# A change to a kernel

A Trainium2 kernel in raw Bass. Each change is traced through the code before it is run; then its result is given, and at the end why.

## The inputs

From the reference program:

~~~python
kernel_name = 'mk_vit_tower_d1_tok_img768_r4_505d01'
~~~

The reference program's inputs, by name, type and shape:

~~~text
x: float32 [32, 3, 96, 96]
L0_tok_stem_w: float32 [96, 3, 4, 4]
L0_tok_stem_b: float32 [96]
L0_tok_bn1_g: float32 [96]
L0_tok_bn1_b: float32 [96]
L0_tok_bn1_m: float32 [96]
L0_tok_bn1_v: float32 [96]
L0_tok_off_w: float32 [32, 96, 4, 4]
L0_tok_off_b: float32 [32]
L0_tok_dcn_w: float32 [192, 96, 4, 4]
L0_tok_dcn_b: float32 [192]
L0_tok_bn2_g: float32 [192]
L0_tok_bn2_b: float32 [192]
L0_tok_bn2_m: float32 [192]
L0_tok_bn2_v: float32 [192]
L0_attn_W_qkv: float32 [192, 576]
L0_attn_W_proj: float32 [192, 192]
L0_attn_b_proj: float32 [192]
L0_attn_gamma: float32 [192]
L0_attn_beta: float32 [192]
L0_attn_random_features: float32 [64, 16]
L0_ffn_Wg: float32 [3, 192]
L0_ffn_W1: float32 [3, 192, 768]
L0_ffn_b1: float32 [3, 768]
L0_ffn_W2: float32 [3, 768, 192]
L0_ffn_b2: float32 [3, 192]
~~~

## The kernel

This version passes the check below. Parts that the changes do not touch are left out, as marked.

~~~python
from contextlib import ExitStack
import numpy as np
import concourse.bass as bass
from concourse import mybir
F32 = mybir.dt.float32
I32 = mybir.dt.int32
ALU = mybir.AluOpType
ACT = mybir.ActivationFunctionType
AX = mybir.AxisListType
IMAGES, CIN, SIDE = 32, 3, 96
STRIDE = 4
C1, C2 = 96, 192
GRID = SIDE // STRIDE
OUT_SIDE = GRID // STRIDE
STEM_K = CIN * STRIDE * STRIDE
STEM_ROWS = 64 + STEM_K
TOK_IMG = OUT_SIDE * OUT_SIDE
TAPS = STRIDE * STRIDE
GROUP = 8
GROUPS = IMAGES // GROUP
SUB = GROUP // 2
ROWS = SUB * GRID
TOK = GROUP * TOK_IMG
SUBTOK = TOK // 2
COLS = TOK * TAPS // 128
FULL = TOK // 128
REST = TOK - 128 * FULL
BATCH = 4
BATCHES = COLS // BATCH
SLOTS = 5
CHUNKS = BATCH * C1 // 128
QUADS = TAPS // BATCH
CELL = 4 * C1
PIXEL = 2 * C1
PAD = GRID
HEADS, DH, M = 12, 16, 64
PAIRS = HEADS // 2
VW = DH + 1
EXPERTS, FF = 3, 768
FCH = FF // 128
TILES = ((0, 108), (108, 108), (216, 72))
TT = 108
ROWTILES = ((0, 128), (128, 128), (256, 32))
SPREAD = 128 * (FULL + 1)
ADDS = ((0, 0), (0, 1), (0, 2), (1, 2), (1, 1), (1, 0), (2, 2), (2, 0), (2, 1))
WIDE = 128
PART = C2 - WIDE
SLOPE = 0.01
EPS = 1e-5
def tables():
# ... lines 51 to 55 left out
    py, px = tok % TOK_IMG // OUT_SIDE, tok % OUT_SIDE
# ... lines 57 to 65 left out
    spread_tok = np.concatenate([np.arange(TOK), np.tile(np.arange(128 * FULL, TOK), QUADS - 1)])
    spread = spread_tok[None, :] // TOK_IMG == np.arange(GROUP)[:, None]
    f = np.float32
    return {
        "ident": np.eye(128, dtype=f),
        "point": point.reshape(128, 2 * COLS).astype(f),
# ... lines 72 to 78 left out
def build(nc, a, out):
    a = dict(a)
    w = {n.split("_", 2)[2] if n.startswith("L0_") else n: ap for n, ap in a.items()}
    table = nc.dram_tensor("cells", (PAD + GROUP * GRID * GRID, PIXEL), F32, kind="Internal").ap()
    out_rows = out.rearrange("b t c -> (b t) c")
    with ExitStack() as ctx:
        def sb(name, shape, dt=F32):
            return ctx.enter_context(nc.sbuf_tensor(name, shape, dt))
        def sem(name):
            return ctx.enter_context(nc.semaphore(name))
# ... lines 89 to 138 left out
        QP_END = 3 * HEADS * M + PAIRS * TOK
# ... lines 140 to 174 left out
        HALF = GRID * C1
# ... lines 176 to 182 left out
        ps = [ctx.enter_context(nc.psum_tensor(f"bank{i}", [128, 512], F32)) for i in range(8)]
# ... lines 184 to 191 left out
        stem_mm, bn_evac, bn_odd, h_ready = sem("stem_mm"), sem("bn_evac"), sem("bn_odd"), sem("h_ready")
        ht_mm, ht_even, ht_odd, h_stored = sem("ht_mm"), sem("ht_even"), sem("ht_odd"), [sem("h_stored0"), sem("h_stored1")]
        off_mm, part_ready, off_tok = sem("off_mm"), sem("part_ready"), sem("off_tok")
        idx_chain, idx_ready = sem("idx_chain"), sem("idx_ready")
        gathered = [sem(f"gathered{i}") for i in range(SLOTS)]
        first_corner, comb_chain, combined = sem("first_corner"), sem("comb_chain"), sem("combined")
        samp_mm, samp_evac = sem("samp_mm"), sem("samp_evac")
        parts_evac, rest_mm = sem("parts_evac"), sem("rest_mm")
        y_folded, y_rest = sem("y_folded"), sem("y_rest")
        dcn_mm, z_evac, h2_ready = sem("dcn_mm"), sem("z_evac"), sem("h2_ready")
        ones_ready, ld_img = sem("ones_ready"), sem("ld_img")
        dcn_scaled, w_dcn_mm, w_dcn_evac = sem("dcn_scaled"), sem("w_dcn_mm"), sem("w_dcn_evac")
        ln_chain, xn_ready = sem("ln_chain"), sem("xn_ready")
        t2_mm, t2_evac = sem("t2_mm"), sem("t2_evac")
        qk_mm, q_copied, q_squared = sem("qk_mm"), sem("q_copied"), sem("q_squared")
        v_mm, v_evac = sem("v_mm"), sem("v_evac")
        feat_mm, exp_done = sem("feat_mm"), sem("exp_done")
        kv_mm, kv_lo, kv_hi = sem("kv_mm"), sem("kv_lo"), sem("kv_hi")
        o_first = sem("o_first")
        out_mm, o_chain, o_evac, xa_ready = sem("out_mm"), sem("o_chain"), sem("o_evac"), sem("xa_ready")
        t3_mm, t3_evac = sem("t3_mm"), sem("t3_evac")
        proj_mm, ln2_chain, xf_ready = sem("proj_mm"), sem("ln2_chain"), sem("xf_ready")
        t4_mm, t4_evac = sem("t4_mm"), sem("t4_evac")
        rt_mm, rt_copied, logit_mm = sem("rt_mm"), sem("rt_copied"), sem("logit_mm")
        chosen_ready, spread_mm, gates_ready = sem("chosen_ready"), sem("spread_mm"), sem("gates_ready")
        gate_chain, logit_chain, logit_ready, prob_half = sem("gate_chain"), sem("logit_chain"), sem("logit_ready"), sem("prob_half")
        up_mm, gelu_done, down_mm, y_added = sem("up_mm"), sem("gelu_done"), sem("down_mm"), sem("y_added")
        y_biased, stored = sem("y_biased"), sem("stored")
        edges, table_in = sem("edges"), sem("table_in")
        pool_turns, dve_turns = sem("pool_turns"), sem("dve_turns")
        IN_SBUF = 2
        def running(k):
            if k < IN_SBUF:
                return acc[:, k % 3, :, :, :]
            return ps[k % 2][:, 0:CHUNKS * 128].rearrange("p (i j c) -> p i j c", i=CHUNKS, j=BATCH)
        def ring_slot(k):
            return (k + 3) % SLOTS
        def slot_done(g, k):
            per = [ring_slot(i) for i in range(BATCHES)]
            return 16 * BATCH * (g * per.count(ring_slot(k)) + per[:k + 1].count(ring_slot(k)))
        EARLY = 3
        HALF_CELLS = PAD + (SUB * GRID - 1) * GRID
        DOWN_PLACES = (((7, 0), (4, 0), (4, 256)), ((7, 256), (4, 0), (4, 256)), ((7, 0), (4, 0), (6, 0)))
        def tile_of(k):
            return k // QUADS
        def tokens_out(t):
            return ps[3][:, C2 * t:C2 * (t + 1)] if t < FULL else ps[2][0:REST, 256:256 + C2]
        def down_out(e, t):
            bank, first = DOWN_PLACES[e][t]
            return ps[bank][:, first:first + C2]
        def lower(i):
            return slice(PART * i, PART * (i + 1))
        def up_bank(g, n):
            return ps[(5, 6, 0, 1)[n % 4]] if g == GROUPS - 1 else ps[5 + n % 2]
        def up_free(g, n):
            back = 4 if g == GROUPS - 1 else 2
            return n - back + 1
        def stem_bank(g, n):
            banks = ((2, 3, 4, 7), (4, 7), (7, 4, 3, 2), (0, 1, 2, 3))[g]
            return ps[banks[n % len(banks)]]
        def row_bank(g, u):
            return ps[u % (4 if g == 0 else 2)]
        def bn_done(g, n):
            return (n + 1) // 2 if g == 0 else 6 + 12 * (g - 1) + n
        def alone(g, s):
            return g in (1, 2) and s == 0
        def later(g):
            return g > 0
        class Chain:
            def __init__(self, eng, s, g, per, n=0):
                self.eng, self.s, self.g, self.per, self.n = eng, s, g, per, n
            def add(self, ins):
                self.n += 1
                ins.then_inc(self.s, 1)
                return self.n
            def wait(self, n=None):
                self.eng.wait_ge(self.s, self.g * self.per + (self.n if n is None else n))
            def link(self, ins):
                self.add(ins)
                self.wait()
            def end(self):
                assert self.n == self.per, (self.n, self.per)
        def steps(step):
            for g in range(GROUPS):
                step(g, g > 0, g < GROUPS - 1)
        block = ctx.enter_context(nc.Block())
        @block.sync
        def _(sp):
            def load_images(g, s):
                second = (g, s) == (0, 1)
                if later(g):
                    sp.wait_ge(x_ready, 1 if (g, s) == (1, 0) else 2 * g + s)
                for b in range(SUB):
                    img = w["x"][bass.ds(g * GROUP + (SUB * s + b), 1)]
                    sp.dma_start((xs_second if second else xs)[GRID * b:GRID * (b + 1), :, :].rearrange("y (c k) x -> y c (k x)", c=CIN),
                                 img.rearrange("n c (y k) x -> (n y) c (k x)", k=STRIDE)).then_inc(x_second if second else x_in, 16)
            def store_cells(g):
                if later(g):
                    for k in range(SLOTS - 1, BATCHES):
                        sp.wait_ge(gathered[ring_slot(k)], slot_done(g - 1, k))
                for s in range(2):
                    sp.wait_ge(ht_even, 6 * g + 3 * (s + 1))
                    sp.wait_ge(ht_odd, 6 * g + 3 * (s + 1))
                    for slot in range(2):
                        first = PAD + s * SUB * GRID * GRID - slot * GRID
                        dst = table[first:first + ROWS * GRID, slot * C1:(slot + 1) * C1]
                        sp.dma_start(dst.rearrange("(p x) c -> p x c", p=ROWS), ht[:, s, :, :]).then_inc(h_stored[s], 16)
            def store_out(g):
                sp.wait_ge(y_added, 9 * (g + 1))
                for t, (t0, n) in enumerate(ROWTILES):
                    if t == FULL:
                        sp.wait_ge(y_rest, g + 1)
                    sp.dma_start(out_rows[bass.ds(g * TOK + t0, n), :], y[0:n, t, :]).then_inc(stored, 16)
            sp.sem_inc(stored, 1)
            for first in (0, 64):
                sp.dma_start(stem_nat[:, first:first + STEM_K], w["stem_w"].rearrange("o c k l -> o (c k l)")).then_inc(ld_stem, 16)
            sp.dma_start(ident[:, :], w["ident"]).then_inc(ld_stem, 16)
            load_images(0, 0)
            load_images(0, 1)
            sp.dma_start(off_nat, w["off_w"].rearrange("o c k l -> o (c k l)")).then_inc(ld_small, 16)
            sp.dma_start(point[:, :], w["point"]).then_inc(ld_small, 16)
            sp.dma_start(rowbase[:, :], w["row"]).then_inc(ld_small, 16)
# ... lines 314 to 351 left out
            def step(g, has_last, has_next):
                if g == 2:
                    load_images(3, 0)
                    load_images(3, 1)
                if has_next:
                    store_cells(g + 1)
                if g == 0:
                    load_images(2, 0)
                    load_images(2, 1)
                if has_last:
                    store_out(g - 1)
# ... lines 363 to 366 left out
        def _(pool):
# ... lines 368 to 371 left out
            def rearrange_rows(g, s):
                if later(g):
                    pool.wait_ge(xt_mm, 6 * g + 3 * s - 3)
                second = (g, s) == (0, 1)
# ... lines 376 to 385 left out
            def pause(g, k):
                if g == 0 and k >= 2:
                    pool.wait_ge(first_corner, k - 1)
                elif g == 0:
                    return
                elif k == 1:
                    pool.wait_ge(v_evac, 3 * g)
# ... lines 393 to 398 left out
            def gather(g):
                pool.wait_ge(idx_ready, 2 * g + 1)
                pool.wait_ge(h_stored[0], 32 * (g + 1))
                for k in range(BATCHES):
                    pause(g, k)
                    if g == 1 and k == EARLY:
                        rearrange_rows(2, 0)
                    if g == 1 and k == SLOTS:
                        rearrange_rows(2, 1)
                    if k == EARLY:
                        pool.wait_ge(h_stored[1], 32 * (g + 1))
                    if k >= SLOTS:
                        pool.wait_ge(combined, BATCH * (BATCHES * g + (k - SLOTS + 1)))
                    elif later(g):
                        last = max(i for i in range(BATCHES) if ring_slot(i) == ring_slot(k))
                        pool.wait_ge(combined, BATCH * (BATCHES * (g - 1) + last + 1))
                    pool.sem_inc(pool_turns, 1)
                    for j in range(BATCH):
                        col = BATCH * k + j
                        pool.indirect_dma_start(
                            ring[:, ring_slot(k), j, :], None, table[0:HALF_CELLS, :] if k < EARLY else table,
                            bass.IndirectOffsetOnAxis(ap=cell[:, col:col + 1], axis=0)).then_inc(gathered[ring_slot(k)], 16)
            for s in range(2):
                rearrange_rows(0, s)
            for s in range(2):
                rearrange_rows(1, s)
            pool.wait_ge(edges, 32)
            pool.wait_ge(nat_mm, 1)
            pool.wait_ge(x_ready, 2)
            gather(0)
            def step(g, has_last, has_next):
                if g == 2:
                    rearrange_rows(3, 0)
                    rearrange_rows(3, 1)
                if has_next:
                    gather(g + 1)
            steps(step)
        @block.tensor
        def _(pe):
            def stem_x(g, s, first=0, last=3):
                pe.wait_ge(x_ready, 2 * g + s + 1)
                for j in range(first, last):
                    u = 3 * s + j
                    if u >= 2:
                        pe.wait_ge(xt_evac, 6 * g + (u - 1))
                    for i in range(4):
                        mm = pe.transpose(ps[5 + u % 2][0:STEM_ROWS, ROWS * i:ROWS * (i + 1)], xr[:, s, 4 * j + i, :],
                                          ident[0:ROWS, 0:ROWS])
                    mm.then_inc(xt_mm, 1)
            def stem_products(g, s, first=0, last=6):
                for i in range(first, last):
                    n = 6 * s + i
                    pe.wait_ge(xt_evac, 6 * g + (3 * s + i // 2 + 1))
                    if n >= 4 and g == 0 and n % 2:
                        pe.wait_ge(bn_odd, (n - 3) // 2)
                    elif g == 1 and n >= 2:
                        pe.wait_ge(bn_evac, bn_done(g, n - 1))
                    elif n >= 4:
                        pe.wait_ge(bn_evac, bn_done(g, n - 3))
                    elif g == 1 and n == 0:
                        pe.wait_ge(idx_ready, 2)
                    elif g == 2 and n == 1:
                        pe.wait_ge(ln2_chain, 3)
                    elif g == 3 and n == 2:
                        pe.wait_ge(z_evac, 3 * g)
                    at = 64 * (i % 2)
                    pe.matmul(stem_bank(g, n)[0:C1, 0:4 * ROWS], w_stem[at:at + STEM_K, :],
                              xt[at:at + STEM_K, 4 * (i // 2):4 * (i // 2) + 4, :], start=True, stop=True).then_inc(stem_mm, 1)
            def stem_rows(g):
                for s in range(2):
                    for j in range(6):
                        u = 6 * s + j
                        pe.wait_ge(h_ready, 6 * g + (3 * s + j // 2 + 1))
                        if u < 2:
                            if later(g):
                                pe.wait_ge(combined, BATCH * BATCHES * g)
                        elif g == 0 and u < 4:
                            pe.wait_ge((bn_evac, bn_odd)[u % 2], 5)
                        elif g == 0:
                            pe.wait_ge((ht_even, ht_odd)[u % 2], u // 2 - 1)
                        else:
                            pe.wait_ge((ht_even, ht_odd)[u % 2], 6 * g + u // 2)
                        for i in range(4):
                            mm = pe.transpose(row_bank(g, u)[0:ROWS, C1 * i:C1 * (i + 1)], h[:, s, 4 * j + i, :],
                                              ident[0:C1, 0:C1])
                        mm.then_inc(ht_mm, 1)
                    if g == 0 and s == 0:
                        pe.wait_ge(nat_evac, 2)
                    if g >= 2 and s == 0:
                        pe.wait_ge(y_added, 9 * (g - 2) + 5)
                    for kw in range(STRIDE):
                        for kh in range(STRIDE):
                            rhs = bass.AP(h, s * GRID * ROWS + kw * ROWS + kh,
                                          [[2 * GRID * ROWS, C1], [STRIDE, SUB * OUT_SIDE], [STRIDE * ROWS, OUT_SIDE]])
                            mm = pe.matmul(ps[4][32 * kh:32 * kh + 32, SUBTOK * s:SUBTOK * (s + 1)],
                                           w_off[:, STRIDE * kh + kw, :], rhs,
                                           start=(kw == 0), stop=(kw == STRIDE - 1), skip_group_check=True)
                    mm.then_inc(off_mm, 1)
            def offsets_by_token(g):
                pe.wait_ge(part_ready, g + 1)
                for t in range(FULL):
                    pe.matmul(ps[4][:, TOK + 32 * t:TOK + 32 * t + 32], part[:, 128 * t:128 * t + 128],
                              fold[:, :].rearrange("p (j q x) -> p q j x", j=4, q=4),
                              start=True, stop=True, skip_group_check=True)
                for q in range(4):
                    mm = pe.matmul(ps[4][32 * q:32 * q + 32, TOK + 64:TOK + 72], part[:, 128 * FULL:TOK],
                                   fold[:, :].rearrange("p (j q x) -> p j q x", j=4, q=4)[:, :, q, :],
                                   start=True, stop=True, skip_group_check=True)
                mm.then_inc(off_tok, 1)
            def dcn_weights(u):
                if u == 0:
                    pe.wait_ge(dcn_scaled, 8)
                    pe.wait_ge(xt_evac, 6)
                    pe.wait_ge(nat_evac, 3)
                if u >= 3:
                    pe.wait_ge(w_dcn_evac, u - 2)
                for i in range(2):
                    n = 2 * u + i
                    for m in range(2):
                        mm = pe.transpose(ps[5 + u % 3][:, C2 * i + 96 * m:C2 * i + 96 * m + 96],
                                          dcn_perm[:, m, n // CHUNKS, 128 * (n % CHUNKS):128 * (n % CHUNKS) + 128], ident[0:96, 0:96])
                mm.then_inc(w_dcn_mm, 1)
            def dcn_bias():
                pe.wait_ge(w_dcn_evac, 4)
                pe.wait_ge(ones_ready, 1)
                for m in range(2):
                    mm = pe.transpose(ps[5][0:1, 96 * m:96 * m + 96], bn_bias[:, 1 + m:2 + m], ident[0:96, 0:96])
                mm.then_inc(w_dcn_mm, 1)
            def dcn_turn(g, k):
                n = BATCHES * g + k
                pe.wait_ge(combined, BATCH * (n + 1))
                if k >= 1:
                    pe.wait_ge(samp_evac, n)
                elif later(g):
                    pe.wait_ge(rt_copied, g)
                else:
                    pe.wait_ge(ht_even, 6)
                    pe.wait_ge(ht_odd, 6)
                for i in range(CHUNKS):
                    mm = pe.transpose(ps[2][:, 128 * i:128 * i + 128],
                                      acc[:, k % 3, i, :, :].rearrange("p j c -> p (j c)"), ident[:, :])
                mm.then_inc(samp_mm, 1)
            def dcn_products(g, k):
                n, t = BATCHES * g + k, tile_of(k)
                pe.wait_ge(samp_evac, n + 1)
                if k == 0 and later(g):
                    pe.wait_ge(logit_ready, g)
                if t < FULL:
                    for i in range(CHUNKS):
                        mm = pe.matmul(tokens_out(t), samp[:, n % 2, i, :], w_dcn[:, CHUNKS * (k % QUADS) + i, :],
                                       start=(k % QUADS == 0 and i == 0),
                                       stop=(k % QUADS == QUADS - 1 and i == CHUNKS - 1))
                else:
                    for i in range(CHUNKS):
# ... lines 553 to 557 left out
            def fold_tokens(g):
                pe.wait_ge(parts_evac, g + 1)
                pe.matmul(tokens_out(FULL), fold[:, :], xn[:, FULL, :], start=True, stop=True).then_inc(rest_mm, 1)
            def fold_experts(g):
                pe.wait_ge(y_added, 9 * (g + 1))
                pe.matmul(ps[7][0:REST, 256:256 + C2], fold[:, :], y_parts[:, :], start=True, stop=True).then_inc(y_folded, 1)
            def last_pieces(g, k):
# ... lines 565 to 577 left out
                elif k == 6:
                    up(g, 1, 1)
                elif k == 7 and g < GROUPS - 2:
                    up(g, 1, 2)
                elif k == 8 and g < GROUPS - 2:
                    down(g, 1, 2)
            def dcn(g, has_last, has_next):
                for k in range(BATCHES):
                    dcn_turn(g, k)
                    if has_last:
                        last_pieces(g - 1, k)
                    if g == 2 and k == BATCHES - 1:
                        stem_x(g + 1, 0, 0, 2)
                    if g == 0 and k < 6:
                        stem_x(1, k // 3, k % 3, k % 3 + 1)
                    dcn_products(g, k)
                    if g == 0 and k < 6:
                        stem_products(1, k // 3, 2 * (k % 3), 2 * (k % 3) + 2)
                if has_last and has_next:
                    down(g - 1, 1, 1)
                fold_tokens(g)
# ... lines 599 to 602 left out
            def channels(g, src, ready, s, tiles):
                for t, (t0, n) in enumerate(tiles):
                    pe.wait_ge(ready, 3 * g + t + 1)
                    for m, (first, last) in enumerate(((0, WIDE), (WIDE, C2))):
                        mm = pe.transpose(ps[m][0:last - first, t0:t0 + n], src[0:n, t, first:last], ident[0:n, 0:n])
                mm.then_inc(s, 1)
            def query_key(g, q, has_next):
                for n in (2 * q, 2 * q + 1):
                    if n >= 3:
                        pe.wait_ge(q_copied, 6 * g + (n - 2))
                        pe.wait_ge(q_squared, 6 * g + (n - 2))
                    elif has_next and n < 2:
                        pe.wait_ge(bn_evac, bn_done(g + 1, 12))
                    elif has_next:
# ... lines 617 to 626 left out
            def value(g, first, last):
                for t in range(first, last):
                    t0, n = TILES[t]
                    if t == 2:
                        pe.wait_ge(v_evac, 3 * g + 1)
                    pe.matmul(ps[t % 2][0:n, 0:C2], lnT[:, 0, t0:t0 + n], w_v[:, 0, :], start=True, stop=False)
                for t in range(first, last):
                    t0, n = TILES[t]
                    pe.matmul(ps[t % 2][0:n, 0:C2], lnT[lower(t % 2), 1, t0:t0 + n], w_v[lower(t % 2), 1, :],
                              start=False, stop=True).then_inc(v_mm, 1)
            def qkv(g, has_next):
                pe.wait_ge(t2_evac, 3 * g + 1)
                query_key(g, 0, has_next)
                value(g, 0, 2)
                query_key(g, 1, has_next)
                value(g, 2, 3)
                query_key(g, 2, has_next)
# ... lines 644 to 691 left out
            def project(g):
                pe.wait_ge(t3_evac, 3 * g + 1)
                for tiles in ((0, 1), (2,)):
                    for t in tiles:
                        t0, n = ROWTILES[t]
                        pe.matmul(ps[2 + t][0:n, 0:C2], lnT[:, 0, t0:t0 + n], w_proj[:, 0, :], start=True, stop=False)
                    pe.wait_ge(t3_evac, 3 * (g + 1))
                    for t in tiles:
                        t0, n = ROWTILES[t]
                        pe.matmul(ps[2 + t][0:n, 0:C2], lnT[lower(t % 2), 1, t0:t0 + n], w_proj[lower(t % 2), 1, :],
                                  start=False, stop=True).then_inc(proj_mm, 1)
            def route(g):
                for m in range(2):
                    for t, (t0, n) in enumerate(ROWTILES):
                        mm = pe.matmul(ps[2][0:96, GROUP * m:GROUP * (m + 1)], xf[0:n, t, 96 * m:96 * m + 96], img[0:n, t, :],
                                       start=(t == 0), stop=(t == 2))
                mm.then_inc(rt_mm, 1)
            def logits(g):
                pe.wait_ge(rt_copied, g + 1)
                for kt in range(2):
                    mm = pe.matmul(ps[3][0:GROUP, 0:EXPERTS], xbar[:, kt, :], w_gate[:, kt, :], start=(kt == 0), stop=(kt == 1))
                mm.then_inc(logit_mm, 1)
            def spread_gates(g):
                pe.wait_ge(chosen_ready, g + 1)
                for t in range(FULL + 1):
                    mm = pe.matmul(ps[4][:, 4 * t:4 * t + 3], spread[0:GROUP, 128 * t:128 * t + 128], chosen[:, :], start=True, stop=True)
                mm.then_inc(spread_mm, 1)
            def up_wide(g, e, q):
                for f in (2 * q, 2 * q + 1):
                    n = FCH * e + f
                    if n == 0:
                        pe.wait_ge(t4_evac, 3 * g + 1)
                    elif n == 1 and later(g):
                        pe.wait_ge(y_added, 9 * (g - 1) + 7)
                    elif up_free(g, n) > 0:
                        pe.wait_ge(gelu_done, 18 * g + up_free(g, n))
                    pe.matmul(up_bank(g, n)[:, 0:TOK], w_up[:, e, 128 * f:128 * f + 128], xfT[:, 0, :], start=True, stop=False)
            def up_rest(g, e, q):
                if e == 0 and q == 0:
                    pe.wait_ge(t4_evac, 3 * (g + 1))
                for i in range(2):
                    pe.matmul(up_bank(g, FCH * e + 2 * q + i)[:, 0:TOK], w_up_rest[lower(i), e, q, :], xfT[lower(i), 1, :],
                              start=False, stop=True).then_inc(up_mm, 1)
            def up(g, e, q):
                up_wide(g, e, q)
                up_rest(g, e, q)
            def down(g, e, t):
                t0, n = ROWTILES[t]
                pe.wait_ge(gelu_done, 18 * g + 6 * (e + 1))
                if e == 0 and t == 1:
                    pe.wait_ge(gates_ready, g + 1)
                if e == 0 and t == 0 and later(g):
                    pe.wait_ge(y_rest, g)
                if e == 1:
                    pe.wait_ge(y_added, 9 * g + 3)
                if e == 2 and t == 1:
                    pe.wait_ge(y_added, 9 * g + 5)
                for f in range(FCH):
# ... lines 750 to 792 left out
            def step(g, has_last, has_next):
# ... lines 794 to 810 left out
                if has_next:
                    stem_rows(g + 1)
                    pe.wait_ge(ht_even, 6 * (g + 2))
                    pe.wait_ge(ht_odd, 6 * (g + 2))
                channels(g, xn, xn_ready, t2_mm, ROWTILES)
                if has_next:
# ... lines 817 to 863 left out
        def _(act):
            def stem_xt(g, s=1):
                act.wait_ge(stem_mm, 12 * g + 6 * s)
                for j in range(3):
                    act.wait_ge(xt_mm, 6 * g + 3 * s + j + 1)
                    act.activation(xt[:, 4 * j:4 * j + 4, :], ps[5 + (3 * s + j) % 2][0:STEM_ROWS, 0:4 * ROWS],
                                   ACT.Copy).then_inc(xt_evac, 1)
            def stem_bn(g, s):
                if later(g):
                    act.wait_ge(off_mm, 2 * (g - 1) + (s + 1))
                for i in range(0, 6, 2 if g == 0 else 1):
                    n = 6 * s + i
                    act.wait_ge(stem_mm, 12 * g + n + 1)
                    first = 8 * (i // 2) + i % 2
                    act.activation(h[:, s, first:first + 7:2, :], stem_bank(g, n)[0:C1, 0:4 * ROWS], ACT.Identity,
                                   bias=bn_bias[:, 0:1], scale=bn_scale[:, 0:1]).then_inc(bn_evac, 1)
            def stem_ht(g):
                for s in range(2):
                    for j in range(0, 6, 1 if alone(g, s) else 2):
                        act.wait_ge(ht_mm, 12 * g + 6 * s + j + 1)
                        act.activation(ht[:, s, 4 * j:4 * j + 4, :], row_bank(g, 6 * s + j)[0:ROWS, 0:4 * C1],
                                       ACT.Copy).then_inc((ht_even, ht_odd)[j % 2], 1)
                        if g == 0:
                            scale_dcn(3 * s + j // 2)
            def stem_turned(i):
                act.wait_ge(stem_mm, 12 + 6 * (i // 3))
                act.wait_ge(xt_mm, 6 + i + 1)
                j = i % 3
                act.activation(xt[:, 4 * j:4 * j + 4, :], ps[5 + i % 2][0:STEM_ROWS, 0:4 * ROWS], ACT.Copy).then_inc(xt_evac, 1)
            def stem_scaled(i):
                half, j = i // 3, i % 3
                act.wait_ge(off_mm, half + 1)
                for n in (6 * half + 2 * j, 6 * half + 2 * j + 1):
                    act.wait_ge(stem_mm, 12 + n + 1)
                    first = 8 * j + n % 2
                    act.activation(h[:, half, first:first + 7:2, :], stem_bank(1, n)[0:C1, 0:4 * ROWS], ACT.Identity,
                                   bias=bn_bias[:, 0:1], scale=bn_scale[:, 0:1]).then_inc(bn_evac, 1)
            def first_corners(g, k):
                act.wait_ge(gathered[ring_slot(k)], slot_done(g, k))
                if k >= IN_SBUF + 2:
                    act.wait_ge(combined, BATCH * (BATCHES * g + k - 1))
                elif k >= IN_SBUF:
                    act.wait_ge(ht_odd, 6)
                elif later(g):
                    act.wait_ge(samp_mm, BATCHES * g)
                for j in range(BATCH):
                    ins = act.activation(running(k)[:, :, j, :], ring[:, ring_slot(k), j, 0:C1].rearrange("p (i c) -> p i c", c=32),
                                         ACT.Copy, scale=corner[:, BATCH * k + j, 0, 0:1])
                ins.then_inc(first_corner, 1)
            def samp_copy(g, k):
                n = BATCHES * g + k
                act.wait_ge(samp_mm, n + 1)
                if n >= 2:
                    act.wait_ge(dcn_mm, n - 1)
                act.activation(samp[:, n % 2, :, :], ps[2][:, 0:CHUNKS * 128].rearrange("p (i t) -> p i t", i=CHUNKS),
                               ACT.Copy).then_inc(samp_evac, 1)
            def scale_dcn(i):
                m, q = i // QUADS, i % QUADS
                act.wait_ge(ld_dcn, 16)
                src = dcn_nat[:, m, :].rearrange("o (i c j q) -> o q i j c", i=CHUNKS, c=32, j=BATCH)[:, q, :, :, :]
                act.activation(dcn_perm[:, m, q, :].rearrange("o (i j c) -> o i j c", i=CHUNKS, j=BATCH), src, ACT.Copy,
                               scale=bn_scale[:, 1 + m:2 + m]).then_inc(dcn_scaled, 1)
            def dcn_weights(u):
                act.wait_ge(w_dcn_mm, u + 1)
                act.activation(w_dcn[:, 2 * u:2 * u + 2, :], ps[5 + u % 3][:, 0:2 * C2].rearrange("p (n c) -> p n c", n=2),
                               ACT.Copy).then_inc(w_dcn_evac, 1)
            def combine_start(g):
                act.wait_ge(idx_ready, 2 * g + 2)
                for k in range(IN_SBUF):
                    first_corners(g, k)
            def last_pieces(g, k):
                if k == 0:
                    gelus(g, 0, 2, 2)
                elif k == 1:
                    gelus(g, 0, 4, 2)
                elif k == 3:
                    gelus(g, 1, 0, 2)
                elif k == 6:
                    gelus(g, 1, 2, 2)
                elif k == 7 and g < GROUPS - 2:
                    gelus(g, 1, 4, 2)
            def combine(g, has_last):
                if later(g):
                    act.wait_ge(out_mm, 6 * g)
                for k in range(IN_SBUF, IN_SBUF + 2):
                    first_corners(g, k)
                for k in range(BATCHES):
                    if IN_SBUF <= k < BATCHES - 2:
                        first_corners(g, k + 2)
                    samp_copy(g, k)
                    if has_last and k == 0:
                        prob_tanh(g - 1)
                    if has_last:
# ... lines 957 to 961 left out
            def combine_first():
                for k in range(BATCHES):
                    if IN_SBUF <= k + 1 < BATCHES:
                        first_corners(0, k + 1)
                    if 1 <= k <= 6:
                        stem_scaled(k - 1)
                    samp_copy(0, k)
                    if k < 6:
                        stem_turned(k)
                act.wait_ge(dcn_mm, BATCHES)
                act.activation(xn[:, FULL, :], ps[2][:, 0:C2], ACT.Copy).then_inc(parts_evac, 1)
            def copy_banks(g, s, dst, done):
                act.wait_ge(s, g + 1)
                act.activation(dst[:, 0, :], ps[0][:, 0:TOK], ACT.Copy).then_inc(done, 1)
                for i in range(2):
                    act.activation(dst[lower(i), 1, :], ps[1][0:PART, 0:TOK], ACT.Copy).then_inc(done, 1)
            def squares(g):
                for n in range(6):
                    act.wait_ge(qk_mm, 6 * g + n + 1)
                    act.activation(qk[64:128, n, :], ps[2 + n % 3][64:128, 0:TOK], ACT.Square).then_inc(q_squared, 1)
            def exps(g):
                for u in range(12):
                    act.wait_ge(feat_mm, 12 * g + u + 1)
                    bank = ps[u % 4]
                    if u < 6:
                        n = TILES[u // 2][1]
                        w0, w1 = (0, 512) if u % 2 == 0 else (512, 768)
                        act.activation(kp[0:n, u // 2, w0:w1], bank[0:n, 0:w1 - w0], ACT.Exp).then_inc(exp_done, 1)
                    else:
                        act.activation(qp[:, u - 6, :], bank[:, 0:TOK], ACT.Exp).then_inc(exp_done, 1)
            def kv_high(g):
                for u in range(6):
                    t, b = u // 2, u % 2
                    ni = TILES[t][1] // TOK_IMG
                    act.wait_ge(kv_mm, 6 * g + u + 1)
                    src = ps[(4, 0, 1)[u % 3]][64:128, 0:306].rearrange("f (p i c) -> f p i c", p=3, i=3)
                    act.activation(kv[64:128, t, 3 * b:3 * b + 3, 0:ni, VW:2 * VW], src[:, :, 0:ni, VW:2 * VW],
                                   ACT.Copy).then_inc(kv_hi, 1)
            def outputs_first(g):
                for u in range(6):
                    t, b = u // 2, u % 2
                    n = TILES[t][1]
                    act.wait_ge(out_mm, 6 * g + u + 1)
                    src = ps[2 + b][0:n, 0:306].rearrange("t (p i c) -> t p i c", p=3, i=3)
                    act.activation(o[0:n, t, 3 * b:3 * b + 3, :], src[:, :, 0, :], ACT.Copy,
                                   scale=own[0:n, 0:1]).then_inc(o_first, 1)
            def gelus(g, e, start=0, count=FCH):
                if e >= 2:
                    act.wait_ge(down_mm, 9 * g + 3 * (e - 1))
                for f in range(start, start + count):
                    n = FCH * e + f
                    act.wait_ge(up_mm, 18 * g + n + 1)
                    act.activation(hid[:, e % 2, f, :], up_bank(g, n)[:, 0:TOK], ACT.Gelu,
                                   bias=b_up[:, n:n + 1]).then_inc(gelu_done, 1)
            def prob_tanh(g):
                act.wait_ge(logit_ready, g + 1)
                act.activation(prob[:, :], logit[:, :], ACT.Tanh, scale=0.5).then_inc(prob_half, 1)
# ... lines 1019 to 1080 left out
        def _(dve):
            def rsqrt(chain, dst, x, ti, tt):
                chain.link(dve.tensor_scalar(ti.bitcast(I32) if ti.dtype != I32 else ti, x.bitcast(I32), 1, None, ALU.logical_shift_right))
                chain.link(dve.tensor_scalar(dst.bitcast(I32), ti, -1.0, float(0x5F3759DF), ALU.mult, ALU.add))
                for _ in range(3):
                    chain.link(dve.tensor_tensor(tt, dst, dst, ALU.mult))
                    chain.link(dve.scalar_tensor_tensor(tt, tt, -0.5, x, ALU.mult, ALU.mult))
                    chain.link(dve.scalar_tensor_tensor(dst, tt, 1.5, dst, ALU.add, ALU.mult))
            RSQRT = 11
            def stem_xt(g, s=0):
                dve.wait_ge(stem_mm, 12 * g + 6 * s)
                for j in range(3):
                    u = 3 * s + j
                    dve.wait_ge(xt_mm, 6 * g + u + 1)
                    dve.tensor_copy(xt[:, 4 * j:4 * j + 4, :], ps[5 + u % 2][0:STEM_ROWS, 0:4 * ROWS]).then_inc(xt_evac, 1)
            def stem_bn_odd(s):
                for i in range(1, 6, 2):
                    n = 6 * s + i
                    dve.wait_ge(stem_mm, n + 1)
                    first = 8 * (i // 2) + 1
                    dve.tensor_scalar(h[:, s, first:first + 7:2, :],
                                      stem_bank(0, n)[0:C1, 0:4 * ROWS].rearrange("c (x r) -> c x r", x=4),
                                      bn_scale[:, 0:1], bn_bias[:, 0:1], ALU.mult, ALU.add).then_inc(bn_odd, 1)
            def leaky(g, s, first=0, last=3):
                for j in range(first, last):
                    dve.wait_ge(bn_evac, bn_done(g, 6 * s + 2 * (j + 1)))
                    if g == 0:
                        dve.wait_ge(bn_odd, 3 * s + j + 1)
                    part_h = h[:, s, 8 * j:8 * j + 8, :]
                    dve.scalar_tensor_tensor(part_h, part_h, SLOPE, part_h, ALU.mult, ALU.max).then_inc(h_ready, 1)
            def stem_ht(g, s, first=1, last=6):
                for j in range(first, last, 2):
                    dve.wait_ge(ht_mm, 12 * g + 6 * s + j + 1)
                    dve.tensor_copy(ht[:, s, 4 * j:4 * j + 4, :], row_bank(g, 6 * s + j)[0:ROWS, 0:4 * C1]).then_inc(ht_odd, 1)
            def part_copy(g):
                dve.wait_ge(off_mm, 2 * (g + 1))
                dve.tensor_scalar(part[:, :], ps[4][:, 0:TOK], offb[:, 0:1], None, ALU.add).then_inc(part_ready, 1)
            def sample_points(g):
                dve.wait_ge(off_tok, g + 1)
                chain = Chain(dve, idx_chain, g, 11)
                chain.link(dve.tensor_tensor(pos[:, :], ps[4][:, TOK:TOK + 2 * COLS], point[:, :], ALU.add))
                chain.link(dve.tensor_scalar(clipped[:, :], pos[:, :], 0.0, float(GRID - 2), ALU.max, ALU.min))
                chain.link(dve.tensor_copy(whole_i[:, :], clipped[:, :]))
                chain.link(dve.tensor_copy(whole[:, :], whole_i[:, :]))
                chain.link(dve.tensor_tensor(above, whole[:, :], clipped[:, :], ALU.is_gt))
                chain.link(dve.tensor_tensor(whole[:, :], whole[:, :], above, ALU.subtract))
                wh = whole[:, :].rearrange("p (c x) -> p c x", x=2)
                chain.add(dve.scalar_tensor_tensor(cell_f[:, :], wh[:, :, 0], float(GRID), wh[:, :, 1], ALU.mult, ALU.add))
                chain.link(dve.tensor_tensor(hat[:, :, 0], pos[:, :], whole[:, :], ALU.subtract))
                dve.tensor_tensor(cell[:, :], cell_f[:, :], rowbase[:, :], ALU.add).then_inc(idx_ready, 1)
                chain.link(dve.tensor_scalar(hat[:, :, 1], hat[:, :, 0], -1.0, None, ALU.add))
                chain.link(dve.scalar_tensor_tensor(hat[:, :, :], hat[:, :, :], -1.0, hat[:, :, :], ALU.mult, ALU.min))
                chain.link(dve.tensor_scalar(hat[:, :, :], hat[:, :, :], 1.0, 0.0, ALU.add, ALU.max))
                hv = hat[:, :, :].rearrange("p (c x) k -> p c x k", x=2)
                hy = hv[:, :, 0, :].unsqueeze(3).to_broadcast([128, COLS, 2, 2])
                hx = hv[:, :, 1, :].unsqueeze(2).to_broadcast([128, COLS, 2, 2])
                dve.tensor_tensor(corner[:, :, :, :], hy, hx, ALU.mult).then_inc(idx_ready, 1)
                chain.end()
            def combine(g, first, last):
                chain = Chain(dve, comb_chain, g, 2 * BATCH * BATCHES, 2 * BATCH * first)
                for k in range(first, last):
                    dve.wait_ge(first_corner, BATCHES * g + k + 1)
                    for c in range(1, 4):
                        for j in range(BATCH):
                            if c > 1:
                                chain.wait(2 * BATCH * k + BATCH * (c - 2) + j + 1)
                            if c == 3 and j == 0 and (k > 2 or k == 2 and later(g)):
                                dve.wait_ge(samp_mm, BATCHES * g + (k - 2))
                            part_sum = running(k)[:, :, j, :]
# ... lines 1150 to 1157 left out
            def dcn_tokens(g, tiles):
                for t in tiles:
# ... lines 1160 to 1164 left out
                    n = ROWTILES[t][1]
                    dve.tensor_tensor(h2[0:n, t, :], tokens_out(t), bias_rows[0:n, :], ALU.add).then_inc(z_evac, 1)
                for t in tiles:
                    dve.wait_ge(z_evac, 3 * g + t + 1)
                    part_h = h2[0:ROWTILES[t][1], t, :]
                    dve.scalar_tensor_tensor(part_h, part_h, SLOPE, part_h, ALU.mult, ALU.max).then_inc(h2_ready, 1)
            def moments(chain, src):
                for t, (t0, n) in enumerate(ROWTILES):
                    chain.add(dve.bn_stats(stats[0:n, t, :], src[0:n, t, :]))
                chain.wait()
                dve.sem_inc(dve_turns, 1)
                for t, (t0, n) in enumerate(ROWTILES):
                    chain.add(dve.bn_aggr(mvar[0:n, t, :], stats[0:n, t, :]))
                chain.wait()
                chain.link(dve.tensor_scalar(rs_x[:, :], mvar[:, :, 1], EPS, None, ALU.add))
                rsqrt(chain, rstd[:, :], rs_x[:, :], rs_i[:, :], rs_t[:, :])
            MOMENTS = 7 + RSQRT
            def norm(t, n, dst, src):
                return dve.tensor_scalar(dst[0:n, t, :], src[0:n, t, :], mvar[0:n, t, 0:1], rstd[0:n, t:t + 1],
                                         ALU.subtract, ALU.mult)
            def norm_in(g):
                chain = Chain(dve, ln_chain, g, MOMENTS)
                dve.wait_ge(h2_ready, 3 * (g + 1))
                moments(chain, h2)
                for t, (t0, n) in enumerate(ROWTILES):
                    norm(t, n, xn, h2).then_inc(xn_ready, 1)
                dve.wait_ge(xn_ready, 3 * (g + 1))
                chain.end()
            def q_copies(g, first, last):
                for n in range(first, last):
                    dve.wait_ge(qk_mm, 6 * g + n + 1)
                    dve.tensor_copy(qk[0:64, n, :], ps[2 + n % 3][0:64, 0:TOK]).then_inc(q_copied, 1)
            def values(g, first, last):
                for t in range(first, last):
                    n = TILES[t][1]
                    dve.wait_ge(v_mm, 3 * g + t + 1)
                    for i in range(n // TOK_IMG):
                        dst = mv[0:n, t, i, :].rearrange("t (h c) -> t h c", c=VW)[:, :, 0:DH]
                        ins = dve.tensor_scalar(dst, ps[t % 2][0:n, 0:C2].rearrange("t (h c) -> t h c", c=DH),
                                                own[0:n, i:i + 1], None, ALU.mult)
                    ins.then_inc(v_evac, 1)
            def add_biases(g):
                dve.wait_ge(t2_mm, g + 1)
                for t, (t0, n) in enumerate(ROWTILES):
                    dve.tensor_tensor(h2[0:n, t, :], h2[0:n, t, :], beta[0:n, :], ALU.add)
                for t, (t0, n) in enumerate(ROWTILES):
                    ins = dve.tensor_tensor(xn[0:n, t, :], xn[0:n, t, :], b_proj[0:n, :], ALU.add)
                ins.then_inc(xn_biased, 1)
            def kv_low(g):
                for u in range(6):
                    t, b = u // 2, u % 2
                    ni = TILES[t][1] // TOK_IMG
                    dve.wait_ge(kv_mm, 6 * g + u + 1)
                    src = ps[(4, 0, 1)[u % 3]][0:64, 0:306].rearrange("f (p i c) -> f p i c", p=3, i=3)
                    dve.tensor_copy(kv[0:64, t, 3 * b:3 * b + 3, 0:ni, 0:VW], src[:, :, 0:ni, 0:VW]).then_inc(kv_lo, 1)
# ... lines 1220 to 1263 left out
            def gate_copy(g):
                dve.wait_ge(rt_mm, g + 1)
                dve.tensor_copy(xbar[:, :, :], ps[2][0:96, 0:2 * GROUP].rearrange("c (m i) -> c m i", m=2)).then_inc(rt_copied, 1)
            def gate_logits(g):
                chain = Chain(dve, logit_chain, g, 2)
                dve.wait_ge(logit_mm, g + 1)
                chain.link(dve.tensor_copy(logit[:, :], ps[3][0:GROUP, 0:EXPERTS]))
                chain.link(dve.tensor_reduce(rmax[:, :], logit[:, :], AX.X, ALU.max))
                dve.tensor_scalar(logit[:, :], logit[:, :], rmax[:, 0:1], None, ALU.subtract).then_inc(logit_ready, 1)
                chain.end()
# ... lines 1274 to 1289 left out
            def gates_copy(g):
                dve.wait_ge(spread_mm, g + 1)
                for t in range(FULL + 1):
                    ins = dve.tensor_copy(gates[:, t, :], ps[4][:, 4 * t:4 * t + 3])
                ins.then_inc(gates_ready, 1)
                dve.wait_ge(gates_ready, g + 1)
# ... lines 1296 to 1325 left out
            def rest_sum(g):
                dve.wait_ge(y_folded, g + 1)
                dve.tensor_tensor(y[0:REST, FULL, :], ps[7][0:REST, 256:256 + C2], y[0:REST, FULL, :], ALU.add).then_inc(y_rest, 1)
# ... lines 1329 to 1342 left out
            stem_bn_odd(0)
            leaky(0, 0)
            stem_bn_odd(1)
            dve.wait_ge(nat_mm, 2)
            dve.tensor_copy(w_off[:, :, :], ps[6][0:C1, 0:512]).then_inc(nat_evac, 1)
            dve.wait_ge(nat_mm, 3)
            dve.wait_ge(ld_small, 16 * 7)
            dve.tensor_copy(w_gate[:, :, :], ps[7][0:96, 0:8].rearrange("p (t e) -> p t e", t=2)[:, :, 0:3])
            dve.tensor_copy(b_up[:, :], ps[7][:, 32:32 + EXPERTS * FCH])
            dve.tensor_tensor(w_feat[0:64, :].rearrange("p (h m) -> p h m", h=4),
                              ps[7][0:64, 64:128].unsqueeze(1).to_broadcast([64, 4, M]),
                              headmask[:, :].rearrange("p (h m) -> p h m", h=4), ALU.mult).then_inc(nat_evac, 1)
            dve.wait_ge(zeroed, 4)
            for j in range(3):
                stem_ht(0, 0, 2 * j + 1, 2 * j + 2)
                leaky(0, 1, j, j + 1)
            stem_ht(0, 1)
            dve.wait_ge(ld_offb, 16)
            part_copy(0)
            sample_points(0)
            for t in range(3):
                unit = mv[:, t, :, :].rearrange("t i (h c) -> t i h c", c=VW)[:, :, :, DH]
                ins = dve.tensor_copy(unit, own[:, :].unsqueeze(2).to_broadcast([TT, 3, HEADS]))
            ins.then_inc(feat_ready, 1)
            def step(g, has_last, has_next):
                if has_last:
                    gate_logits(g - 1)
                    if g >= 2:
                        rest_sum(g - 2)
                    combine(g, 2, 3)
                    gate(g - 1)
                    combine(g, 3, 5)
                    gates_copy(g - 1)
                    combine(g, 5, 7)
                    add_experts(g - 1, 0, 3)
                    combine(g, 7, BATCHES)
                    if g == 1:
                        leaky(2, 0)
                        leaky(2, 1)
                        add_experts(0, 3, 5)
                else:
                    combine(g, 2, 3)
                    for i in range(6):
                        combine(g, 3 + i, 4 + i)
                        leaky(1, i // 3, i % 3, i % 3 + 1)
                if g == 2:
                    stem_xt(g + 1)
                dcn_tokens(g, range(FULL))
                dcn_tokens(g, range(FULL, FULL + 1))
                if not has_last:
                    dve.wait_ge(ld_attn, 16 * 15)
                norm_in(g)
                if g >= 2:
                    add_experts(g - 1, 3, 5)
                if g == 2:
                    leaky(g + 1, 0)
                    for j in range(3):
                        leaky(g + 1, 1, j, j + 1)
                        stem_ht(g + 1, 0, 2 * j + 1, 2 * j + 2)
                if has_next:
                    stem_ht(g + 1, 1)
                    part_copy(g + 1)
                    sample_points(g + 1)
                q_copies(g, 0, 2)
                values(g, 0, 2)
                q_copies(g, 2, 4)
                values(g, 2, 3)
                q_copies(g, 4, 6)
                add_biases(g)
                kv_low(g)
                outputs(g)
                norms_out(g)
                if has_next:
                    combine(g + 1, 0, 1)
                if has_last:
                    add_experts(g - 1, 5, 9)
                gate_copy(g)
                if has_next:
                    combine(g + 1, 1, 2)
                if not has_last:
                    dve.wait_ge(ld_ffn, 16 * 13)
            dve.wait_ge(table_in, 1)
            combine(0, 0, 2)
            steps(step)
            gate_logits(GROUPS - 1)
            rest_sum(GROUPS - 2)
            gate(GROUPS - 1)
            gates_copy(GROUPS - 1)
            add_experts(GROUPS - 1, 0, 3)
            add_experts(GROUPS - 1, 3, 5)
            add_experts(GROUPS - 1, 5, 9)
            rest_sum(GROUPS - 1)
_INS = ["x", "L0_tok_stem_w", "L0_tok_stem_b", "L0_tok_bn1_g", "L0_tok_bn1_b", "L0_tok_bn1_m", "L0_tok_bn1_v",
        "L0_tok_off_w", "L0_tok_off_b", "L0_tok_dcn_w", "L0_tok_dcn_b", "L0_tok_bn2_g", "L0_tok_bn2_b", "L0_tok_bn2_m",
        "L0_tok_bn2_v", "L0_attn_W_qkv", "L0_attn_W_proj", "L0_attn_b_proj", "L0_attn_gamma", "L0_attn_beta",
        "L0_attn_random_features", "L0_ffn_Wg", "L0_ffn_W1", "L0_ffn_b1", "L0_ffn_W2", "L0_ffn_b2"]
def kernel(**inputs):
    import numpy as _np
    import concourse.bacc as _bacc
    from concourse import mybir as _mybir
    from concourse.bass_utils import run_bass_kernel_spmd as _run
    nc = _bacc.Bacc("TRN2", target_bir_lowering=False, num_devices=1)
    arrays, aps = {}, {}
    for name in _INS:
        x = _np.ascontiguousarray(inputs[name])
        arrays[f"in_{name}_dram"] = x
        aps[name] = nc.dram_tensor(f"in_{name}_dram", x.shape, _mybir.dt.from_np(x.dtype), kind="ExternalInput").ap()
    for name, x in tables().items():
        arrays[f"table_{name}_dram"] = x
        aps[name] = nc.dram_tensor(f"table_{name}_dram", x.shape, _mybir.dt.from_np(x.dtype), kind="ExternalInput").ap()
    out = nc.dram_tensor("out_0_dram", (IMAGES, TOK_IMG, C2), _mybir.dt.float32, kind="ExternalOutput").ap()
    build(nc, aps, out)
    r = _run(nc, [arrays], core_ids=[0])
    return r.results[0]["out_0_dram"]
~~~

## The check

Each version is built for the chip and then run in the instruction-level simulator with its race detector on. The run must end, and the outputs must be finite and agree with the reference within bounds. A version can fail by a data race, a semaphore race, a deadlock, NaN or inf, wrong values, a read of memory that it has not written, or a refusal by the build. The simulator fills memory that was never written with NaN and refuses most reads of bytes that still belong to an earlier tile.

## Change 1, to the kernel above

~~~diff
--- before.py
+++ after.py
@@ -250,7 +250,7 @@
             banks = ((2, 3, 4, 7), (4, 7), (7, 4, 3, 2), (0, 1, 2, 3))[g]
             return ps[banks[n % len(banks)]]
         def row_bank(g, u):
-            return ps[u % (4 if g == 0 else 2)]
+            return ps[u % (4 if g == 0 or u >= 6 else 2)]
         def bn_done(g, n):
             return (n + 1) // 2 if g == 0 else 6 + 12 * (g - 1) + n
         def alone(g, s):
@@ -474,8 +474,10 @@
                                 pe.wait_ge(combined, BATCH * BATCHES * g)
                         elif g == 0 and u < 4:
                             pe.wait_ge((bn_evac, bn_odd)[u % 2], 5)
-                        elif g == 0:
-                            pe.wait_ge((ht_even, ht_odd)[u % 2], u // 2 - 1)
+                        elif u in (6, 7) and later(g):
+                            pe.wait_ge(z_evac, 3 * g)
+                        elif g == 0 or u >= 8:
+                            pe.wait_ge((ht_even, ht_odd)[u % 2], 6 * g + u // 2 - 1)
                         else:
                             pe.wait_ge((ht_even, ht_odd)[u % 2], 6 * g + u // 2)
                         for i in range(4):
@@ -1400,6 +1402,8 @@
                         leaky(g + 1, 1, j, j + 1)
                         stem_ht(g + 1, 0, 2 * j + 1, 2 * j + 2)
                 if has_next:
+                    if alone(g + 1, 0):
+                        dve.wait_ge(ht_odd, 6 * (g + 1) + 3)
                     stem_ht(g + 1, 1)
                     part_copy(g + 1)
                     sample_points(g + 1)
~~~

### Trace

1. The hunks, in order.
 - `row_bank`: for g >= 1, u = 6..11 move from banks 0,1,0,1,0,1 to 2,3,0,1,2,3. u = 0..5 stay on 0/1, and g = 0 is unchanged.
 - `stem_rows` on PE: u = 6, 7 for later g now wait `z_evac >= 3g`. u = 8..11 wait `ht_even`/`ht_odd >= 6g + u//2 - 1` instead of `6g + u//2`.
 - DVE `step`: a wait `ht_odd >= 6(g+1)+3` is placed before `stem_ht(g + 1, 1)` when g+1 is 1 or 2.

2. Do the new counts protect reused banks? Take g = 1, where `ht_even` and `ht_odd` start at 6.
 - u=8 writes bank 0, last used by u=4. The copies of u=0,2,4 raise `ht_even` to 9, and the wait is 6+4-1 = 9.
 - u=9 writes bank 1, last used by u=5; it waits `ht_odd >= 9`.
 - u=10 and u=11 write banks 2 and 3, last used by u=6 and u=7; both wait for 10, the fourth copy.
 For g = 0 the formula still gives u//2 - 1. The counts are exact.

3. Who held banks 2 and 3 before u=6? `tokens_out` puts tiles 0 and 1 in `ps[3]` and tile 2 in `ps[2]`. `stem_rows(g)` is called in step g-1, whose `dcn_tokens` raises `z_evac` to 3(g-1)+3 = 3g with the last tile. ACT's read `xn[:, FULL, :], ps[2][:, 0:C2]` feeds `parts_evac`, which `fold_tokens` waits for on PE. The last `samp_copy` is covered by `samp_evac` in `dcn_products`. These readers have finished.

4. Can a stem product still sit in bank 2 or 3? For g=1 the banks are 4 and 7, so no. For g=2 they are (7,4,3,2), so n=10 is in bank 3 and n=11 in bank 2. u=6 needs only `h_ready >= 16`, which implies evacuation through n=7 alone. However, DVE runs `leaky(2, 1)`, whose last turn waits `bn_done(2, 12)`, before `dcn_tokens(1, ...)`. `z_evac >= 6` therefore implies every g=2 evacuation.

5. For g=3 the banks are (0,1,2,3): n=10 in bank 2, n=11 in bank 3. Here `dcn_tokens(2)` precedes `leaky(3, ...)`, so `z_evac >= 9` proves nothing about n=10, and `h_ready >= 22` gives n <= 7. Another wait is needed. PE has already passed u=2, which waits `ht_even >= 19`; that increment comes from ACT's `stem_ht(3)`. This one call also copies s=1, which needs h_ready for s=1 and hence all of `stem_bn(3, 1)`. ACT's step is left out, but `stem_bn(3, 1)` cannot come after the call without a hang in the original. ACT is strict FIFO, so `ht_even >= 19` means the n=10 and n=11 reads are over. u=6 and u=7 are covered. The guard on u=0 against n=8 in bank 0 is not in the printed lines, and this change does not touch it.

6. Does anything later meet the new transposes? After `stem_rows(g + 1)`, PE waits for both `ht` semaphores at 6(g+2), so all twelve copies are done before `channels` and `query_key` write. `DOWN_PLACES` uses banks 7, 4, 6 and `running(k)` uses 0/1. Even u is copied by ACT from banks 0/2. Odd u is on banks 1/3, copied by DVE, or by ACT when alone.

7. `ht_odd` has two incrementing engines when g is 1 or 2: ACT for s=0, DVE for s=1. Formerly PE's u=7 waited `ht_odd >= 6g+3`, keeping DVE behind ACT. That wait is gone; could DVE's first increment stand in for ACT's third and release u=9 early? The new `dve.wait_ge(ht_odd, 6 * (g + 1) + 3)` comes before `stem_ht(g + 1, 1)` and restores the order. Group 3 has DVE as its only odd copier.

8. Can that DVE wait hang? It needs u=1,3,5 transposed and copied by ACT. Their `h_ready` comes from leaky calls already issued: step 0 for group 1, and before `dcn_tokens(1)` for group 2. The waits for u=2..5 are met by ACT itself. The old code made DVE depend on the same count through u=7. The PE wait on `z_evac` depends on `dcn_tokens`, ahead of every `stem_ht(g+1)` wait on DVE. No cycle appears.

9. Is `ht` overwritten while still being stored? u=0 waits `combined >= 36g`; those gathers waited for both `h_stored` halves of the previous group. The earlier s=1 copies stay safe.

10. The forecast is a pass. The riskiest access is u=6 of group 3 writing bank 2 after stem product n=10, closed by u=2's `ht_even` wait plus ACT order. What remains is the unseen step code.

Verdict before the run: it passes the check (chance of passing: 89 in 100).

### Result

The version passed the check. It also gave the right result on a Trainium2 chip.

## Why change 1 passed

A near version failed with a semaphore race:

~~~text
SemaphoreRace: DVE (I-4545) increments semaphore 127:ht_odd from 9 to 10 and is not ordered after SP (I-136)'s wait for it >= 9, which can be met by Activation (I-3353) (incremented it to 9) and also by this update: on hardware the wait may pass after either.
~~~

From that version to this one:

~~~diff
--- before.py
+++ after.py
@@ -1403,4 +1403,6 @@
                         stem_ht(g + 1, 0, 2 * j + 1, 2 * j + 2)
                 if has_next:
+                    if alone(g + 1, 0):
+                        dve.wait_ge(ht_odd, 6 * (g + 1) + 3)
                     stem_ht(g + 1, 1)
                     part_copy(g + 1)
~~~

The weak place is `ht_odd` in groups 1 and 2. `alone(g, s)` makes ACT copy the odd tiles of half 0, three increments, and DVE copies those of half 1. For group 1 the count goes 6 to 9 by ACT, then 10 to 12 by DVE. SP's `store_cells` waits `ht_odd` at `6 * g + 3 * (s + 1)`, which is 9 for its first half.

Before the change, PE's u = 7 waited `ht_odd` at 6g + 3 = 9, so DVE's first copy, which needs that tile's `ht_mm`, came after ACT's third increment. The change makes u = 7 wait `z_evac` instead, and that count says nothing about ACT's odd copies. The new `dve.wait_ge(ht_odd, 6 * (g + 1) + 3)` restores the order before `stem_ht(g + 1, 1)`.

The near version differs only by lacking that `if alone` line and its wait. Its message names DVE's update from 9 to 10 and SP's wait for 9, which Activation's increment can meet and so can DVE's. That the pair is SP's first-half wait in `store_cells(1)` is likely, from the value. The deciding rule is that a later increment that could meet a `>=` wait in place of one it counts must be ordered after the wait or after the increments that the wait counts. A premature pass would let SP store half 0 of `ht` before ACT's last odd copy; not run on a chip.

The trace in hindsight. The forecast was right. Step 7 decided it: it found the two engines that increment `ht_odd`, the lost wait at u = 7 and the DVE line that replaces it. It tested PE's u = 9 as the wait at risk, whereas the message names SP's; both ask for 9 in group 1, and the same line orders DVE behind ACT's third increment for both.

Step 5 rested on the left-out ACT order, inferred from the absence of a hang, and step 8 on left-out PE and ACT step lines. The pass and the right chip result agree with the bank handover in steps 3 to 5 and the absence of a deadlock in step 8. The guard on u = 0 against stem product n = 8 in group 3 remains unprinted.

To carry over. When a change removes or lowers a wait on a semaphore that two engines increment in turn, list every engine that waits on it, here SP, ACT and DVE as well as PE, and check that, for each such wait for less than both engines' increments together, the second incrementer is still ordered behind the first one's last increment or behind the wait itself.
